# A change to a kernel

A Trainium2 kernel in raw Bass. Each change is traced through the code before it is run; then its result is given, and at the end why.

## The inputs

From the reference program:

~~~python
kernel_name = 'mk_vit_tower_d1_tok_img2048_r4_6f97e8'
~~~

The reference program's inputs, by name, type and shape:

~~~text
x: float32 [16, 256, 64, 2]
L0_tok_log_dt: float32 [256]
L0_tok_B_ri: float32 [256, 64, 2]
L0_tok_inv_A_real: float32 [256, 64]
L0_tok_A_imag: float32 [256, 64]
L0_attn_wq: float32 [512, 512]
L0_attn_wk: float32 [512, 512]
L0_attn_wv: float32 [512, 512]
L0_attn_wo: float32 [512, 512]
L0_ffn_router_w: float32 [32, 512]
L0_ffn_e_bias: float32 [32]
L0_ffn_W_gate: float32 [32, 512, 256]
L0_ffn_W_up: float32 [32, 512, 256]
L0_ffn_W_down: float32 [32, 256, 512]
L0_ffn_shared_gate: float32 [512, 512]
L0_ffn_shared_up: float32 [512, 512]
L0_ffn_shared_down: float32 [512, 512]
~~~

## The kernel

This version passes the check below. Parts that the changes do not touch are left out, as marked.

~~~python
import numpy as np
import concourse.bass as bass
from concourse import mybir
from contextlib import ExitStack
F32 = mybir.dt.float32
BF16 = mybir.dt.bfloat16
F32R = mybir.dt.float32r
I32 = mybir.dt.int32
U32 = mybir.dt.uint32
ALU = mybir.AluOpType
ACT = mybir.ActivationFunctionType
AX = mybir.AxisListType
P = 128
NB, S, D = 16, 256, 512
T = NB * S
NT = T // P
# ... lines 17 to 21 left out
START = 4
# ... lines 23 to 28 left out
def start(eng, made):
    for s in made:
        eng.sem_inc(s, START)
class Chain:
    def __init__(self, eng, sem):
        self.eng, self.sem, self.base, self.n = eng, sem, 0, 0
# ... lines 35 to 37 left out
    def wait(self):
        self.eng.wait_ge(self.sem, self.base + self.n + START)
# ... lines 40 to 42 left out
    def enter(self, i, per):
        self.outer, self.per = self.base + self.n, per
        self.base, self.n = self.outer + i * per, 0
    def leave(self, trips):
        assert self.n == self.per, (self.n, self.per)
        self.base, self.n = self.outer + self.per * trips, 0
def state_space(nc, c_in, params, h_dram):
    with ExitStack() as ctx:
        sb = lambda name, shape, dt=F32: ctx.enter_context(nc.sbuf_tensor(name, shape, dt))
# ... lines 52 to 76 left out
        def _(sp):
            start(sp, made)
            sp.dma_start(prm[:, :, :], params[:, :, :]).then_inc(prm_in, 16)
            with sp.Fori(0, NCHUNK // 2) as i:
                for u in range(2):
                    sp.wait_ge(c_free[u], i + START)
                    sp.dma_start(cin[:, u], c_in[:, bass.ds(i * (2 * JG) + u * JG, JG), :, :]).then_inc(c_loaded[u], 16)
        @block.scalar
        def _(act):
# ... lines 86 to 88 left out
            with act.Fori(0, NCHUNK // 2) as i:
                for u in range(2):
# ... lines 91 to 96 left out
                    for h2 in range(2):
                        for a in range(NHI):
                            p0 = h2 * 64 + a * NB
                            j0 = i * (2 * JG) + u * JG
                            dst = h_dram.rearrange("(c j e) d -> e c j d", c=NB, e=2)[
                                h2, :, bass.ds(j0, JG), a * LO:(a + 1) * LO]
# ... lines 103 to 106 left out
        def _(dve):
# ... lines 108 to 163 left out
            with dve.Fori(0, NCHUNK // 2) as i:
                ch.enter(i, 2 * 39)
                for u in range(2):
                    js = bass.ds(i * (2 * JG) + u * JG, JG)
# ... lines 168 to 174 left out
                    dve.sem_inc(c_free[u], 1)
# ... lines 176 to 181 left out
                    dve.sem_inc(qw_ready[u], 1)
                ch.leave(NCHUNK // 2)
        @block.tensor
        def _(pe):
            with pe.Fori(0, NCHUNK // 2) as i:
                for u in range(2):
                    pe.wait_ge(qw_ready[u], i + 1 + START)
                    pe.wait_ge(kout_ready[u], i * 4 + START)
                    pe.sem_inc(pe_turns, 1)
# ... lines 191 to 203 left out
def layernorm_stats(nc, ctx, name):
    sb = lambda n, shape: ctx.enter_context(nc.sbuf_tensor(name + n, shape, F32))
    return sb("_stat", [P, NT, 6]), sb("_mv", [P, NT, 2]), sb("_rstd", [P, NT])
def attention(nc, res, h_dram, wqkvo, rope_tab, ident_in, identb_in, mask_in, headmask_in):
    with ExitStack() as ctx:
        sb = lambda name, shape, dt=F32: ctx.enter_context(nc.sbuf_tensor(name, shape, dt))
# ... lines 210 to 267 left out
        def turns(eng, body, enter=None, leave=None):
            body(Turn("first", -1))
            with eng.Fori(0, LOOP) as i:
                if enter:
                    enter(i)
                body(Turn("loop", i))
# ... lines 274 to 287 left out
        def _(pool):
            def body(t):
                if t.projects():
# ... lines 291 to 295 left out
                    pool.sem_inc(pool_pace, 1)
# ... lines 297 to 344 left out
        def _(dve):
# ... lines 346 to 351 left out
            for k in range(NT):
# ... lines 353 to 356 left out
            for k in range(NT):
                ch.did(v.bn_aggr(mv[:, k, :], stat[:, k, :]))
            ch.wait()
            dve.sem_inc(rstd_ready, 1)
# ... lines 361 to 363 left out
            dve.sem_inc(setup, 1)
            def body(t):
                G = lambda g: t.b * NG + g
                B1 = t.b + 1
                for g in range(NG):
                    if t.attends():
# ... lines 370 to 375 left out
                        if g == 0:
                            for u in range(2):
                                n, before = t.pj(f"O{u}")
                                dve.wait_ge(pj_full[n], before + 1 + START)
                                slot = res[:, bass.ds(t.b * 2 + u, 1), :] if t.kind == "loop" else res[:, t.b * 2 + u:t.b * 2 + u + 1, :]
                                v.tensor_tensor(slot, pj[n][:, :].unsqueeze(1), slot, ALU.add).then_inc(pj_free[n], 1)
                    if g == 0 and t.projects():
                        for u in range(2):
                            k = B1 * 2 + u
                            at = (lambda a: a[:, bass.ds(k, 1)]) if t.kind == "loop" else (lambda a: a[:, k:k + 1])
                            src = res[:, bass.ds(k + 2, 1), :] if t.kind == "loop" else res[:, k + 2:k + 3, :]
# ... lines 387 to 424 left out
            with dve.Fori(0, LOOP) as i:
                ch.enter(i, NG * (3 + 1) + 4 * 3)
                body(Turn("loop", i))
# ... lines 428 to 498 left out
                            last = nc.tensor.transpose(pta[:, h, :], p0[:, h, :], ident[:])
                        last.then_inc(pta_full, 1)
                        pe.wait_ge(p_ready, G(g) * 2 + 2 + START)
                        pe.wait_ge(ptb_free, G(g) + START)
                        for h in range(GH):
                            last = nc.tensor.transpose(ptb[:, h, :], p1[:, h, 0:P], ident[:])
                        last.then_inc(ptb_full, 1)
                        pe.wait_ge(pta_free, G(g) * 2 + 1 + START)
                        for h in range(GH):
                            last = nc.tensor.transpose(pta[:, h, :], p1[:, h, P:S], ident[:])
                        last.then_inc(pta_full, 1)
                        if g == 0:
                            pe.wait_ge(vcur_ready, t.b + 1 + START)
                        pe.wait_ge(ptb_free, G(g) + 1 + START)
                        pe.wait_ge(oT_ready, G(g) + START)
                        for k in range(2):
                            if k == 1:
                                pe.wait_ge(pta_free, G(g) * 2 + 2 + START)
                            for h in range(GH):
                                rows = slice(32 * h, 32 * h + 32)
                                head = slice((g * GH + h) * DH, (g * GH + h + 1) * DH)
                                src = pt1[:, h, :] if k else pt0[:, h, :]
                                cols = slice(P, S) if k else slice(0, S)
                                mm(od[rows, 0, cols], vcur[:, k, head], src, start=(k == 0), stop=(k == 1), skip_group_check=True)
                                last = mm(od[rows, 1, cols], ones[:], src, start=False, stop=(k == 1), skip_group_check=True)
                        last.then_inc(od_full, 1)
            turns(pe, body)
            pe.wait_ge(oT_ready, NB * NG + START)
            n, before = Turn("last", NB - 1).pj("O0")
            for u in range(2):
                pe.wait_ge(pj_free[u], before + 1 + START)
                out_proj(u, u)
NE, NGRP, GE = 32, 8, 4
TOPG, TOPK = 3, 4
CAP = -(-5 * T // (4 * NE))
HALF = CAP // 2
DI = 256
ROUTE_SCALE = 2.5
PER_BLOCK = 82
FAR = 1 << 20
def feed_forward(nc, res, rw_in, bias_in, ident_in, tri_in, ones_in, iota_in, shared_w, xn_dram, table, out):
    TQ = 4
    TB = TQ * P
    NBLK = T // TB
    with ExitStack() as ctx:
        sb = lambda name, shape, dt=F32: ctx.enter_context(nc.sbuf_tensor(name, shape, dt))
        sem, made = semaphores(nc, ctx)
        rw = sb("rw", [P, NG, NE])
        rwh = sb("rwh", [P, NG, NE], F32R)
        rwl = sb("rwl", [P, NG, NE], F32R)
        bias = sb("bias", [P, NE])
        ident = sb("ident2", [P, P])
        tri = sb("tri", [P, P], BF16)
        ones = sb("ones2", [P, P], BF16)
        iota = sb("iota", [P, 3, NE])
        w = sb("w_shared", [P, 3, NG, D])
        wh = sb("wh_shared", [P, 3, NG, D], F32R)
        wl = sb("wl_shared", [P, 3, NG, D], F32R)
        stat, mv = sb("stat2", [P, TQ, 6]), sb("mv2", [P, TQ, 2])
        vare, half, rstd = sb("vare2", [P, TQ]), sb("half2", [P, TQ]), sb("rstd2", [P, TQ])
        xn = sb("xn2", [P, TQ, D])
        xh = sb("xh2", [P, NG, TB], F32R)
        xl = sb("xl2", [P, NG, TB], F32R)
        lgT = sb("lgT", [NE, TB])
        score = sb("score", [P, TQ, NE])
        sc = sb("sc", [P, TQ, NE])
        ga = sb("ga", [P, 4, TQ * NGRP])
        gs = sb("gs", [P, TQ, NGRP])
        gpick = sb("gpick", [P, 2, TQ, NGRP])
        gmask = sb("gmask", [P, TQ, NGRP])
        gcand = sb("gcand", [P, TQ, NGRP])
        best = sb("best", [P, 2, TQ])
        cand = sb("cand", [P, 2, TQ, NE])
        oh = sb("oh", [P, TOPK, TQ, NE])
        picked = sb("picked", [P, TQ, TOPK, NE])
        chosenb = sb("chosenb", [P, TQ, NE], BF16)
        place = sb("place", [P, TQ, NE])
        carry = sb("carry", [P, NE])
        wsel = sb("wsel", [P, TQ, TOPK])
        wsum = sb("wsum", [P, TQ])
# ... lines 579 to 585 stand in the diff
        hh = sb("hh", [P, NG, TB], F32R)
        hl = sb("hl", [P, NG, TB], F32R)
        ys = sb("ys", [P, 2, D])
        bank = lambda name, shape: ctx.enter_context(nc.psum_tensor(name, shape, F32))
        tp = [bank("tp0", [P, TB]), bank("tp1", [P, TB])]
        pg = [bank(f"pg{u}", [P, TB]) for u in range(2)]
        pu = [bank(f"pu{u}", [P, TB]) for u in range(2)]
        py = [bank(f"py{u}", [P, D]) for u in range(2)]
        two = lambda name: [sem(f"{name}{u}") for u in range(2)]
        small_in, w_in, w_split, chain = sem("small_in"), [sem(f"w_in{k}") for k in range(3)], sem("w_split"), sem("ffn_dve")
        wh_done, pool_set, empty_out = sem("wh_done"), sem("pool_set"), sem("empty_out")
        mv_ready, rstd_ready, xn_ready, xn_stored = sem("mv_ready"), sem("rstd_ready"), sem("xn2_ready"), sem("xn2_stored")
        tp_full, tp_free, xh_ready = two("tp_full"), two("tp_free"), sem("xh_ready")
        lgT_ready, score_ready, chosen_ready = sem("lgT_ready"), sem("score_ready"), sem("chosen_ready")
        gu_full, sg_ready, h_ready, hf_ready, hh_ready = two("gu_full"), two("sg_ready"), sem("h_ready"), two("hf_ready"), sem("hh_ready")
        py_full, py_free, ys_free = two("py_full"), two("py_free"), two("ys_free")
        slots_ready, scattered, out_stored = sem("slots_ready"), sem("scattered"), sem("out_stored")
        pace_p, pace_a = sem("ffn_pool_pace"), sem("ffn_act_pace")
        slots_out = ctx.enter_context(nc.semaphore("slots_out"))
        block = ctx.enter_context(nc.Block())
        def turns(eng, body, enter=None, leave=None):
            body("first", -1)
            with eng.Fori(0, NBLK - 1) as i:
                if enter:
                    enter(i)
                body("loop", i)
                if leave:
                    leave()
# ... lines 614 to 622 stand in the diff
            for dst, src in ((ident, ident_in), (rw, rw_in), (bias, bias_in), (tri, tri_in), (ones, ones_in), (iota, iota_in)):
                sp.dma_start(dst[:], src[:]).then_inc(small_in, 16)
            for k in range(3):
                sp.dma_start(w[:, k], shared_w[:, k]).then_inc(w_in[k], 16)
            sp.wait_ge(pool_set, 2 + START)
            sp.dma_start(table.rearrange("(p s) c -> p (s c)", p=P), empty[:]).then_inc(empty_out, 16)
            xrows = xn_dram.rearrange("(t p) d -> p t d", p=P)
            rows = out.rearrange("(t p) d -> p t d", p=P)
            def body(kind, n):
                if kind != "last":
                    sp.wait_ge(xn_ready, (n + 1) * TQ + TQ + START)
                    dst = xrows[:, bass.ds(n * TQ + TQ, TQ), :] if kind == "loop" else xrows[:, 0:TQ, :]
                    sp.dma_start(dst, xn[:]).then_inc(xn_stored, 16)
                if kind != "first":
                    for u in range(2):
                        sp.wait_ge(ys_free[u], n * 2 + 2 + START)
                    at = bass.ds(n * TQ, TQ) if kind == "loop" else slice(n * TQ, n * TQ + TQ)
                    src = bass.ds(n * TQ + 2, TQ) if kind == "loop" else slice(n * TQ + 2, n * TQ + 2 + TQ)
                    sp.dma_start(rows[:, at, :], res[:, src, :]).then_inc(out_stored, 16)
            turns(sp, body)
            sp.wait_ge(xn_stored, 16 * NBLK + START)
            sp.wait_ge(out_stored, 16 * NBLK + START)
            sp.wait_ge(empty_out, 16 + START)
        @block.gpsimd
        def _(pool):
            g = nc.gpsimd
            ev = empty[:].rearrange("p (s c) -> p s c", c=2)
# ... lines 650 to 689 stand in the diff
            mm = nc.tensor.matmul
            def exact(dst, terms):
                parts = [(a[x], b[y]) for a, b in terms for x, y in ((0, 0), (0, 1), (1, 0))]
                for m, (a, b) in enumerate(parts):
                    last = mm(dst, a, b, start=(m == 0), stop=(m == len(parts) - 1))
                return last
            def prepare(n):
                pe.wait_ge(xn_ready, n * TQ + TQ + START)
                for c in range(NG):
                    b, before = tp_use(f"x{c}", n)
                    pe.wait_ge(tp_free[b], before + START)
                    for q in range(TQ):
                        last = nc.tensor.transpose(tp[b][:, q * P:(q + 1) * P], xn[:, q, c * P:(c + 1) * P], ident[:])
                    last.then_inc(tp_full[b], 1)
            def logits(n):
                b, before = tp_use("lg", n)
                pe.wait_ge(tp_free[b], before + START)
                pe.wait_ge(tp_free[1], tp_use("x3", n)[1] + 1 + START)
                exact(tp[b][0:NE, :], [((rwh[:, c, :], rwl[:, c, :]), (xh[:, c, :], xl[:, c, :])) for c in range(NG)]
                      ).then_inc(tp_full[b], 1)
            def scores(n):
                b, before = tp_use("lt", n)
                pe.wait_ge(tp_free[b], before + START)
                pe.wait_ge(lgT_ready, n + 1 + START)
                for q in range(TQ):
                    last = nc.tensor.transpose(tp[b][:, q * NE:(q + 1) * NE], lgT[:, q * P:(q + 1) * P], ident[0:NE, 0:NE])
                last.then_inc(tp_full[b], 1)
            def count(n):
                b, before = tp_use("count", n)
                pe.wait_ge(chosen_ready, n + 1 + START)
                pe.wait_ge(tp_free[b], before + START)
                cnt = tp[b][:, 0:(TQ + 1) * NE].rearrange("p (q e) -> p q e", e=NE)
                for q in range(TQ):
                    mm(cnt[:, TQ, :], ones[:], chosenb[:, q, :], start=(q == 0), stop=(q == TQ - 1))
                mm(cnt[:, 0:TQ, :], tri[:], chosenb[:], start=True, stop=False, skip_group_check=True)
                for q in range(TQ - 1):
                    src = chosenb[:, q:q + 1, :].to_broadcast([P, TQ - 1 - q, NE])
                    last = mm(cnt[:, q + 1:TQ, :], ones[:], src, start=False, stop=(q == TQ - 2), skip_group_check=True)
                last.then_inc(tp_full[b], 1)
            def body(kind, n):
                if kind == "first":
                    prepare(0)
                    pe.wait_ge(w_split, 1 + START)
                    logits(0)
                    scores(0)
                    return
                for f in range(NG):
                    u = f % 2
                    pe.wait_ge(hf_ready[u], n * 2 + f // 2 + START)
                    if kind == "loop" and f == 0 or kind == "last":
                        pe.wait_ge(w_split, 4 + START)
                    for dst, k in ((pg, 0), (pu, 1)):
                        cols = slice(f * P, (f + 1) * P)
# ... lines 743 to 760 stand in the diff
            pe.wait_ge(small_in, 96 + START)
            turns(pe, body)
        @block.scalar
        def _(act):
            A = nc.scalar.activation
            act.wait_ge(small_in, 96 + START)
            A(rwh[:], rw[:], ACT.Copy).then_inc(wh_done, 1)
            def split_high(k):
                act.wait_ge(w_in[k], 16 + START)
                A(wh[:, k], w[:, k], ACT.Copy).then_inc(wh_done, 1)
            def prepare(n):
                for c in range(NG):
                    b, before = tp_use(f"x{c}", n)
                    act.wait_ge(tp_full[b], before + 1 + START)
                    A(xh[:, c, :], tp[b][:], ACT.Copy).then_inc(xh_ready, 1)
            def scores(n):
                b, before = tp_use("lg", n)
                act.wait_ge(tp_full[b], before + 1 + START)
                A(lgT[:], tp[b][0:NE, :], ACT.Copy).then_inc(lgT_ready, 1)
                act.wait_ge(lgT_ready, n + 1 + START)
                act.sem_inc(tp_free[b], 1)
                b, before = tp_use("lt", n)
                act.wait_ge(tp_full[b], before + 1 + START)
                A(score[:].rearrange("p q e -> p (q e)"), tp[b][:, 0:TQ * NE], ACT.Sigmoid).then_inc(score_ready, 1)
                act.wait_ge(score_ready, n + 1 + START)
                act.sem_inc(tp_free[b], 1)
            def body(kind, n):
                if kind == "first":
                    prepare(0)
                    for k in range(3):
                        split_high(k)
                    scores(0)
                    return
                for f in range(NG):
                    u = f % 2
                    act.wait_ge(hf_ready[u], n * 2 + f // 2 + START)
                    act.wait_ge(gu_full[u], n * 2 + (f // 2 + 1) + START)
                    A(sg[:, u], pg[u][:], ACT.Silu).then_inc(sg_ready[u], 1)
                    act.wait_ge(hf_ready[u], n * 2 + (f // 2 + 1) + START)
# ... lines 800 to 806 stand in the diff
                    A(ys[:, u], py[u][:], ACT.Copy).then_inc(py_free[u], 1)
                if kind == "loop":
                    scores(n + 1)
            turns(act, body)
        @block.vector
        def _(dve):
            v = nc.vector
            ch = Chain(dve, chain)
            TT = lambda o, a, b, op: ch.did(v.tensor_tensor(o, a, b, op))
            along = lambda a, m: a.unsqueeze(2).to_broadcast([P, TQ, m])
            row = lambda k, m: iota[:, k:k + 1, 0:m].to_broadcast([P, TQ, m])
            def statistics(kind, n):
                for q in range(TQ):
                    at = bass.ds(n * TQ + (TQ + q + 2), 1) if kind == "loop" else slice(q + 2, q + 3)
                    ch.did(v.bn_stats(stat[:, q, :], res[:, at, :]))
                ch.wait()
                for q in range(TQ):
                    ch.did(v.bn_aggr(mv[:, q, :], stat[:, q, :]))
                ch.wait()
                v.tensor_scalar(vare[:], mv[:, :, 1], 1e-5, None, ALU.add).then_inc(mv_ready, 1)
            def normalise(kind, n):
                dve.wait_ge(xn_stored, (n + 1) * 16 + START)
                dve.wait_ge(tp_full[1], tp_use("x3", n)[1] + 1 + START) if kind == "loop" else None
                dve.wait_ge(rstd_ready, n + 2 + START)
                for q in range(TQ):
                    at = bass.ds(n * TQ + (TQ + q + 2), 1) if kind == "loop" else slice(q + 2, q + 3)
                    v.tensor_scalar(xn[:, q:q + 1, :], res[:, at, :], mv[:, q, 0:1], rstd[:, q:q + 1],
                                    ALU.subtract, ALU.mult).then_inc(xn_ready, 1)
            def lower_x(n):
                for c in range(NG):
                    b, before = tp_use(f"x{c}", n)
                    dve.wait_ge(xh_ready, n * NG + (c + 1) + START)
                    v.tensor_tensor(xl[:, c, :], tp[b][:], xh[:, c, :].bitcast(F32), ALU.subtract).then_inc(tp_free[b], 1)
            def first_best(cand_, best_, pick, values, k, m):
                ch.step(v.tensor_reduce(best_, values, AX.X, ALU.max))
                ch.step(v.tensor_tensor(cand_, values, along(best_, m), ALU.is_equal))
                ch.step(v.tensor_tensor(cand_, cand_, row(k, m), ALU.mult))
                ch.step(v.tensor_reduce(best_, cand_, AX.X, ALU.min))
                ch.step(v.tensor_tensor(pick, row(k, m), along(best_, m), ALU.is_equal))
            four = sc[:].rearrange("p t (g m) -> p (t g) m", m=GE)
            def pick_groups(n):
                dve.wait_ge(score_ready, n + 1 + START)
                ch.step(v.tensor_tensor(sc[:], score[:], bias[:, :].unsqueeze(1).to_broadcast([P, TQ, NE]), ALU.add))
                TT(ga[:, 0], four[:, :, 0], four[:, :, 1], ALU.max)
                TT(ga[:, 1], four[:, :, 2], four[:, :, 3], ALU.max)
                TT(ga[:, 2], four[:, :, 0], four[:, :, 1], ALU.add)
                TT(ga[:, 3], four[:, :, 2], four[:, :, 3], ALU.add)
                ch.wait()
                gsf = gs[:].rearrange("p t g -> p (t g)")
                TT(gsf, ga[:, 0], ga[:, 1], ALU.add)
                TT(ga[:, 2], ga[:, 2], ga[:, 3], ALU.max)
                ch.wait()
                ch.step(v.tensor_tensor(gsf, gsf, ga[:, 2], ALU.max))
                for k in range(TOPG):
                    pick = gpick[:, k % 2] if k else gmask[:]
                    first_best(gcand[:], best[:, k % 2], pick, gs[:], 1, NGRP)
                    ch.did(v.scalar_tensor_tensor(gs[:], pick, -1e30, gs[:], ALU.mult, ALU.add))
                    if k:
                        TT(gmask[:], gmask[:], pick, ALU.add)
                    ch.wait()
                ch.step(v.tensor_tensor(four, four, gmask[:].rearrange("p t g -> p (t g)").unsqueeze(2).to_broadcast(
                    [P, TQ * NGRP, GE]), ALU.mult))
            def pick_expert(k):
                ch.wait()
                first_best(cand[:, k % 2], best[:, k % 2], oh[:, k], sc[:], 0, NE)
                ch.did(v.scalar_tensor_tensor(sc[:], oh[:, k], -1e30, sc[:], ALU.mult, ALU.add))
                TT(picked[:, :, k, :], oh[:, k], score[:], ALU.mult)
            def weigh(n):
                ch.wait()
                TT(cand[:, 0], oh[:, 0], oh[:, 1], ALU.add)
                TT(cand[:, 1], oh[:, 2], oh[:, 3], ALU.add)
                ch.wait()
                ch.did(v.tensor_reduce(wsel[:], picked[:], AX.X, ALU.add))
                v.tensor_tensor(chosenb[:], cand[:, 0], cand[:, 1], ALU.add).then_inc(chosen_ready, 1)
                ch.wait()
# ... lines 882 to 888 stand in the diff
                b, before = tp_use("count", n)
                dve.wait_ge(tp_full[b], before + 1 + START)
                cnt = tp[b][:, 0:(TQ + 1) * NE].rearrange("p (q e) -> p q e", e=NE)
                ch.step(v.tensor_tensor(place[:], cnt[:, 0:TQ], carry[:].unsqueeze(1).to_broadcast([P, TQ, NE]), ALU.add))
                v.tensor_tensor(carry[:], cnt[:, TQ], carry[:], ALU.add).then_inc(tp_free[b], 1)
                ch.did(v.tensor_scalar(cand[:, 0], place[:], float(CAP), float(FAR), ALU.is_ge, ALU.mult))
                ch.step(v.tensor_tensor(place[:], place[:], row(2, NE), ALU.add))
                ch.step(v.tensor_tensor(place[:], place[:], cand[:, 0], ALU.add))
                for k in range(TOPK):
                    TT(picked[:, :, k, :], oh[:, k], place[:], ALU.mult)
                ch.wait()
                ch.step(v.tensor_reduce(slotf[:], picked[:], AX.X, ALU.add))
                v.tensor_copy(slots[:], slotf[:]).then_inc(slots_ready, 1)
            def hidden(n, f):
                u = f % 2
                dve.wait_ge(sg_ready[u], n * 2 + (f // 2 + 1) + START)
                v.tensor_tensor(hf[:, u], pu[u][:], sg[:, u], ALU.mult).then_inc(hf_ready[u], 1)
            def lower_h(n, f):
                dve.wait_ge(hh_ready, n * NG + (f + 1) + START)
                v.tensor_tensor(hl[:, f], hf[:, f % 2], hh[:, f].bitcast(F32), ALU.subtract).then_inc(h_ready, 1)
            def body(kind, n):
                if kind == "first":
                    statistics(kind, n)
                    normalise(kind, n)
                    dve.wait_ge(small_in, 96 + START)
                    dve.wait_ge(wh_done, 1 + START)
                    v.tensor_tensor(rwl[:], rw[:], rwh[:].bitcast(F32), ALU.subtract).then_inc(w_split, 1)
                    lower_x(0)
                    for k in range(3):
                        dve.wait_ge(wh_done, k + 2 + START)
                        v.tensor_tensor(wl[:, k], w[:, k], wh[:, k].bitcast(F32), ALU.subtract).then_inc(w_split, 1)
                    return
                hidden(n, 0)
                if kind == "loop":
                    statistics(kind, n)
# ... lines 924 to 944 stand in the diff
                ch.enter(i, PER_BLOCK)
                body("loop", i)
                ch.leave(NBLK - 1)
            body("last", NBLK - 1)
def experts(nc, gate_in, up_in, down_in, ident_in, xn_dram, table, out):
    NI = DI // P
    R = 4
    with ExitStack() as ctx:
        sb = lambda name, shape, dt=F32: ctx.enter_context(nc.sbuf_tensor(name, shape, dt))
        sem, made = semaphores(nc, ctx)
        ident = sb("ident4", [P, P])
        wg = sb("wg", [P, R, NG, DI])
        wu = sb("wu", [P, R, NG, DI])
        wd = sb("wd", [P, R, NI, D])
        wdh = sb("wdh", [P, 2, NI, D], F32R)
        wdl = sb("wdl", [P, 2, NI, D], F32R)
        tab = sb("tab", [2 * NE, HALF, 2])
        tokens = sb("tokens", [HALF, 2 * NE], I32)
        weight = sb("weight", [HALF, 2 * NE])
        xtok = sb("xtok", [HALF, R, 2], I32)
        ytok = sb("ytok", [HALF, R, 2], I32)
        xg = sb("xg", [HALF, R, 2, D])
        xT = sb("xTe", [P, 2, NG, CAP])
        sg = sb("sge", [P, 2, NI, CAP])
        hf = sb("hfe", [P, 2, NI, CAP])
        hh = sb("hhe", [P, 2, NI, CAP], F32R)
        hl = sb("hle", [P, 2, NI, CAP], F32R)
        y = sb("y", [HALF, R, 2, D])
        bank = lambda name, shape: ctx.enter_context(nc.psum_tensor(name, shape, F32))
        px = [bank(f"px{k}", [P, 2, CAP]) for k in range(2)]
        pg = [bank(f"peg{k}", [P, NI, CAP]) for k in range(2)]
        pu = [bank(f"peu{k}", [P, NI, CAP]) for k in range(2)]
        py = [bank(f"pey{k}", [P, D]) for k in range(2)]
        ident_loaded, cleared = sem("ident_loaded"), sem("cleared")
        tab_loaded, tab_turned, tab_ready = sem("tab_loaded"), sem("tab_turned"), sem("tab_ready")
        gu_loaded, d_loaded = [[sem(f"{name}{k}") for k in range(R)] for name in ("gu_loaded", "d_loaded")]
        x_full, xT_ready, gu_full, sg_ready = sem("x_full"), sem("xT_ready"), sem("egu_full"), sem("esg_ready")
        hf_ready, hh_ready, h_ready = sem("ehf_ready"), sem("ehh_ready"), sem("eh_ready")
        wdh_ready, wd_ready = sem("wdh_ready"), sem("wd_ready")
        y_full, y_ready, y_done = sem("ey_full"), sem("ey_ready"), sem("ey_done")
        x_loaded, y_added = [[ctx.enter_context(nc.semaphore(f"{name}{k}")) for k in range(R)]
                             for name in ("x_loaded", "y_added")]
        xpicked, ypicked = sem("xpicked"), sem("ypicked")
        pace = sem("expert_pace")
        block = ctx.enter_context(nc.Block())
        class Expert:
            def __init__(self, i, c):
                self.i, self.c, self.n = i, c, i * R + c
                self.slot, self.turn = c % R, i + c // R
                self.half = c % 2
            def ahead(self, k):
                return Expert(self.i, self.c + k)
            def columns(self):
                return bass.ds(self.i * (2 * R) + 2 * self.c, 2)
        def each(eng, body, first, last):
            turns = (last - first) // R
            with eng.Fori(0, turns) as i:
                for k in range(R):
                    body(Expert(i, first + k))
            for c in range(first + turns * R, last):
                body(Expert(0, c))
        @block.sync
        def _(sp):
            start(sp, made)
            sp.dma_start(tab[:], table.rearrange("(g s) c -> g s c", s=HALF)).then_inc(tab_loaded, 16)
            sp.dma_start(ident[:], ident_in[:]).then_inc(ident_loaded, 16)
            def load(e):
                k, at = e.slot, bass.ds(e.n, 1)
                sp.wait_ge(gu_full, e.n - R + 1 + START)
                sp.dma_start(wg[:, k:k + 1], gate_in[:, at]).then_inc(gu_loaded[k], 16)
                sp.dma_start(wu[:, k:k + 1], up_in[:, at]).then_inc(gu_loaded[k], 16)
                sp.wait_ge(wd_ready, e.n - R + 1 + START)
                sp.dma_start(wd[:, k:k + 1], down_in[:, at]).then_inc(d_loaded[k], 16)
            each(sp, load, 0, NE)
        @block.gpsimd
        def _(pool):
            g = nc.gpsimd
            pool.wait_ge(cleared, 1 + START)
            pool.wait_ge(tab_ready, 2 + START)
            def gather(e):
                k = e.slot
                pool.wait_ge(x_full, e.n - R + 1 + START)
                pool.sem_inc(pace, 1)
                g.tensor_copy(xtok[:, k], tokens[:, e.columns()]).then_inc(xpicked, 1)
                pool.wait_ge(xpicked, e.n + 1 + START)
                pool.sem_inc(pace, 1)
                for h in range(2):
                    g.indirect_dma_start(xg[:, k, h, :], None, xn_dram[:, :],
                                         bass.IndirectOffsetOnAxis(xtok[:, k, h:h + 1].bitcast(U32), 0),
                                         bounds_check=T - 1, oob_is_err=False).then_inc(x_loaded[k], 16)
            def add(e, first=False):
                k = e.slot
                if not first:
                    last = e.ahead(-1)
                    pool.wait_ge(y_added[last.slot], last.turn * 32 + 32)
                    pool.sem_inc(y_done, 1)
                pool.wait_ge(y_ready, e.n + 1 + START)
                pool.sem_inc(pace, 1)
                g.tensor_copy(ytok[:, k], tokens[:, e.columns()]).then_inc(ypicked, 1)
                pool.wait_ge(ypicked, e.n + 1 + START)
                pool.sem_inc(pace, 1)
                for h in range(2):
                    g.indirect_dma_start(out[:, :], bass.IndirectOffsetOnAxis(ytok[:, k, h:h + 1].bitcast(U32), 0),
                                         y[:, k, h, :], None, bounds_check=T - 1, oob_is_err=False,
# ... lines 1049 to 1112 left out
        def _(act):
# ... lines 1114 to 1124 left out
            def scale(e):
                act.wait_ge(y_done, e.n - R + 1 + START)
                act.wait_ge(y_full, e.n + 1 + START)
                act.sem_inc(pace, 1)
                for h in range(2):
                    last = A(y[:, e.slot, h, :], py[h][0:HALF, :], ACT.Copy,
                             scale=weight[:, bass.ds(e.i * (2 * R) + (2 * e.c + h), 1)])
# ... lines 1132 to 1168 left out
def build(nc, c_in, params, wqkvo, rope_tab, ident_in, identb_in, mask_in, headmask_in, rw_in, bias_in,
# ... lines 1170 to 1172 left out
    table = nc.dram_tensor("slot_table", (NE * CAP, 2), F32, kind="Internal").ap()
    state_space(nc, c_in, params, h_dram)
    with ExitStack() as ctx:
        sb = lambda name, shape, dt=F32: ctx.enter_context(nc.sbuf_tensor(name, shape, dt))
        res = sb("res", [P, 2 + NT, D])
        attention(nc, res, h_dram, wqkvo, rope_tab, ident_in, identb_in, mask_in, headmask_in)
        feed_forward(nc, res, rw_in, bias_in, ident_in, tri_in, ones_in, iota_in, shared_w, xn_dram, table, out)
    experts(nc, gate_in, up_in, down_in, ident_in, xn_dram, table, out)
def kernel(x, L0_tok_log_dt, L0_tok_B_ri, L0_tok_inv_A_real, L0_tok_A_imag, L0_attn_wq, L0_attn_wk, L0_attn_wv,
# ... lines 1182 to 1214 left out
    iota = np.broadcast_to(np.stack([e - NE, e - NGRP, e * CAP]), (P, 3, NE))
    ins = {
        "c_in": c_in, "params": params, "wqkvo": wqkvo, "rope": rope, "ident": ident, "identb": ident.astype(bf),
        "mask": mask, "headmask": headmask, "rw": rw, "ebias": ebias, "tri": tri, "ones": np.ones((P, P), bf),
        "iota": iota, "shared_w": shared_w, "gate": experts_lay(L0_ffn_W_gate), "up": experts_lay(L0_ffn_W_up),
# ... lines 1220 to 1231 left out
~~~

## The check

Each version is built for the chip and then run in the instruction-level simulator with its race detector on. The run must end, and the outputs must be finite and agree with the reference within bounds. A version can fail by a data race, a semaphore race, a deadlock, NaN or inf, wrong values, a read of memory that it has not written, or a refusal by the build. The simulator fills memory that was never written with NaN and refuses most reads of bytes that still belong to an earlier tile.

## Change 1, to the kernel above

~~~diff
--- before.py
+++ after.py
@@ -579,7 +579,7 @@
         slotf = sb("slotf", [P, TQ, TOPK])
         slots = sb("slots", [P, TQ, TOPK], I32)
         tw = sb("tw", [P, TQ, TOPK, 2])
-        tok = sb("tok", [P, NT], I32)
+        tok = sb("tok", [P, NT + TQ], I32)
         empty = sb("empty", [P, 2 * NE * CAP // P])
         sg = sb("sg", [P, 2, TB])
         hf = sb("hf", [P, 2, TB])
@@ -614,9 +614,11 @@
             body("last", NBLK - 1)
         def tp_use(name, n):
             if name == "count":
-                return 0, n * 4 + 3
+                return 0, n * 4 + (3 if isinstance(n, int) else 6)
             k = ["x0", "x1", "x2", "x3", "lg", "lt"].index(name)
-            return k % 2, (n * 4 if k % 2 == 0 else n * 3) + k // 2
+            if k % 2:
+                return 1, n * 3 + k // 2
+            return 0, k // 2 if isinstance(n, int) else n * 4 + (k // 2 - 1)
         @block.sync
         def _(sp):
             start(sp, made)
@@ -650,40 +652,40 @@
             g.memset(ev[:, :, 0], float(FAR)).then_inc(pool_set, 1)
             g.memset(ev[:, :, 1], 0.0).then_inc(pool_set, 1)
             g.memset(half[:], -0.5).then_inc(pool_set, 1)
-            g.iota(tok[:], [[P, NT]], base=0, channel_multiplier=1).then_inc(pool_set, 1)
-            pool.wait_ge(pool_set, 4 + START)
+            g.memset(slots[:], FAR).then_inc(pool_set, 1)
+            g.memset(tw[:], 0.0).then_inc(pool_set, 1)
+            g.iota(tok[:], [[P, NT + TQ]], base=-TB, channel_multiplier=1).then_inc(pool_set, 1)
+            pool.wait_ge(pool_set, 6 + START)
+            def scatter(kind, n, tks, before):
+                pool.wait_ge(slots_ready, n + 1 + START)
+                if kind == "loop":
+                    pool.sem_inc(pace_p, 1)
+                for k in range(TOPK):
+                    g.tensor_copy(tw[:, :, k, 0], tks).then_inc(pool_set, 1)
+                pool.wait_ge(pool_set, 6 + TOPK + before * TOPK + START)
+                pool.wait_ge(empty_out, 16 + START)
+                for q in range(TQ):
+                    for k in range(TOPK):
+                        g.indirect_dma_start(
+                            table[:, :], bass.IndirectOffsetOnAxis(slots[:, q, k:k + 1].bitcast(U32), 0),
+                            tw[:, q, k, :], None, bounds_check=NE * CAP - 1, oob_is_err=False).then_inc(slots_out, 16)
+                pool.wait_ge(slots_out, before * (16 * TQ * TOPK) + 16 * TQ * TOPK)
+                pool.sem_inc(scattered, 1)
             def body(kind, n):
                 if kind != "last":
                     pool.wait_ge(mv_ready, n + 2 + START)
                     pool.sem_inc(pace_p, 1)
                     g.tensor_tensor(rstd[:], vare[:], half[:], ALU.pow).then_inc(rstd_ready, 1)
                 if kind != "first":
+                    scatter(kind, n - 1, tok[:, bass.ds(n * TQ, TQ)] if kind == "loop" else tok[:, n * TQ:n * TQ + TQ], n)
                     for q in range(TQ):
                         u = q % 2
                         pool.wait_ge(py_free[u], n * 2 + (q // 2 + 1) + START)
                         pool.sem_inc(pace_p, 1)
                         at = bass.ds(n * TQ + (q + 2), 1) if kind == "loop" else slice(n * TQ + q + 2, n * TQ + q + 3)
                         g.tensor_tensor(res[:, at, :], ys[:, u:u + 1, :], res[:, at, :], ALU.add).then_inc(ys_free[u], 1)
-                    pool.wait_ge(slots_ready, n + 1 + START)
-                    if n is NBLK - 1 or kind == "loop":
-                        pool.sem_inc(pace_p, 1)
-                    tks = tok[:, bass.ds(n * TQ, TQ)] if kind == "loop" else tok[:, n * TQ:n * TQ + TQ]
-                    for k in range(TOPK):
-                        g.tensor_copy(tw[:, :, k, 0], tks).then_inc(pool_set, 1)
-                    pool.wait_ge(pool_set, 4 + TOPK + n * TOPK + START)
-                    if kind == "loop":
-                        pool.sem_inc(pace_p, 1)
-                    else:
-                        pool.wait_ge(empty_out, 16 + START)
-                    if kind == "loop":
-                        pool.wait_ge(empty_out, 16 + START)
-                    for q in range(TQ):
-                        for k in range(TOPK):
-                            g.indirect_dma_start(
-                                table[:, :], bass.IndirectOffsetOnAxis(slots[:, q, k:k + 1].bitcast(U32), 0),
-                                tw[:, q, k, :], None, bounds_check=NE * CAP - 1, oob_is_err=False).then_inc(slots_out, 16)
-                    pool.wait_ge(slots_out, n * (16 * TQ * TOPK) + 16 * TQ * TOPK)
-                    pool.sem_inc(scattered, 1)
+                if kind == "last":
+                    scatter(kind, n, tok[:, NT:NT + TQ], NBLK)
             turns(pool, body)
         @block.tensor
         def _(pe):
@@ -743,18 +745,18 @@
                         last = exact(dst[u][:], [((wh[:, k, c, cols], wl[:, k, c, cols]), (xh[:, c, :], xl[:, c, :]))
                                                  for c in range(NG)])
                     last.then_inc(gu_full[u], 1)
+                if kind == "loop":
+                    prepare(n + 1)
                 pe.wait_ge(h_ready, n * NG + NG + START)
                 for q in range(TQ):
                     u = q % 2
-                    if q == 1:
+                    if q == 3:
                         count(n)
-                        if kind == "loop":
-                            prepare(n + 1)
                     pe.wait_ge(py_free[u], n * 2 + q // 2 + START)
                     cols = slice(q * P, (q + 1) * P)
                     exact(py[u][:], [((hh[:, f, cols], hl[:, f, cols]), (wh[:, 2, f, :], wl[:, 2, f, :])) for f in range(NG)]
                           ).then_inc(py_full[u], 1)
-                    if kind == "loop" and q == 2:
+                    if kind == "loop" and q == 1:
                         logits(n + 1)
                 if kind == "loop":
                     scores(n + 1)
@@ -800,7 +802,7 @@
                     A(hh[:, f], hf[:, u], ACT.Copy).then_inc(hh_ready, 1)
                 for q in range(TQ):
                     u = q % 2
-                    if q == 1 and kind == "loop":
+                    if q == 0 and kind == "loop":
                         prepare(n + 1)
                     act.wait_ge(ys_free[u], n * 2 + q // 2 + START)
                     act.wait_ge(py_full[u], n * 2 + (q // 2 + 1) + START)
@@ -882,7 +884,7 @@
                 ch.step(v.tensor_reduce(wsum[:], wsel[:], AX.X, ALU.add))
                 ch.step(v.tensor_scalar(wsum[:], wsum[:], 1e-20, None, ALU.add))
                 ch.step(v.reciprocal(wsum[:], wsum[:]))
-                dve.wait_ge(scattered, n + START)
+                dve.wait_ge(scattered, n + 1 + START)
                 ch.step(v.tensor_tensor(wsel[:], wsel[:], wsum[:].unsqueeze(2).to_broadcast([P, TQ, TOPK]), ALU.mult))
                 ch.did(v.tensor_scalar(tw[:, :, :, 1], wsel[:], ROUTE_SCALE, None, ALU.mult))
             def give_slots(n):
@@ -924,21 +926,21 @@
                 pick_groups(n)
                 lower_h(n, 0)
                 hidden(n, 1)
+                if kind == "loop":
+                    normalise(kind, n)
                 pick_expert(0)
-                pick_expert(1)
                 lower_h(n, 1)
                 hidden(n, 2)
-                if kind == "loop":
-                    normalise(kind, n)
+                pick_expert(1)
                 pick_expert(2)
-                pick_expert(3)
                 lower_h(n, 2)
                 hidden(n, 3)
-                weigh(n)
                 lower_h(n, 3)
-                give_slots(n)
                 if kind == "loop":
                     lower_x(n + 1)
+                pick_expert(3)
+                weigh(n)
+                give_slots(n)
             ch.did(v.memset(carry[:], 0.0))
             body("first", -1)
             with dve.Fori(0, NBLK - 1) as i:
~~~

### Trace

1. The diff, in order.
   - `tok` grows from NT to NT+TQ columns (32 to 36), 16 bytes more per partition.
   - `tp_use` renumbers the uses of bank `tp0`. `count` becomes n*4+6 in the loop and x0/x2/lg become n*4+(k//2-1). Bank `tp1` keeps n*3+k//2.
   - Pool adds memsets of `slots` and `tw` and an iota base of -TB. The `pool_set` totals move from 4 to 6. The scatter moves one block later, with an extra scatter after the last block.
   - PE: `prepare(n+1)` moves ahead of the `h_ready` wait, `logits(n+1)` goes after q=1, and `count(n)` goes before q=3.
   - ACT: `prepare(n+1)` moves to q=0.
   - DVE: `weigh` waits for `scattered` n+1. `normalise`, the `pick_expert` calls, `lower_x`, `weigh` and `give_slots` change places.

2. `tok`: iota gives column j the value 128*j + p - 512. Trip n=1 scatters block 0 from `tok[:, 4:8]`, which holds 0+p, 128+p and so on, correct for block 0. The last body (n=7) takes `tok[:, 28:32]` for block 6, then `tok[:, NT:NT + TQ]` = 32:36 for block 7. The index stays within 36 columns. The values match the blocks.

3. Does the trip n=0 scatter read unwritten bytes or write the table? It passes n-1 = -1, so `slots_ready` is waited at 0+START, met at once. `slots` was filled by `g.memset(slots[:], FAR)` and `tw` by `g.memset(tw[:], 0.0)`, both counted before `pool.wait_ge(pool_set, 6 + START)`. The slots are 1048576, above NE*CAP-1 = 32*160-1 = 5119, and `oob_is_err=False` drops them. All bytes read are written.

4. Scatter counts: six setup increments, then four copies per scatter. The wait is 6+4+before*4, so before=0 gives 10 and before=8 gives 42, equal to 6+9*4. `slots_out` is waited at 256 for before=0 and 2304 for before=8, equal to nine scatters of 16 DMAs at 16. The counts agree.

5. Can DVE overwrite `tw` or `slots` while a scatter reads them? In body n, `dve.wait_ge(scattered, n + 1 + START)` precedes the `tw` write and `give_slots`. By then the dummy and the scatters of blocks 0 to n-1 have incremented n+1 times in all. Every scatter reading the old contents has completed, and the pool memsets precede the first increment. That hazard is closed by this wait.

6. Pool order against DVE for n=0: rstd needs `mv_ready` 2, which comes from `statistics` after `hidden(n, 0)`. The dummy scatter needs `empty_out`. Then `scattered` is 1 and `weigh(0)` can pass. There is no cycle through `scattered`.

7. Bank `tp0` numbering against PE issue order. The first body uses x0(0), x2(0), lg(0), numbered 0, 1, 2. Trip n=0 uses x0(1), x2(1), lg(1), count(0), and the formulas give 3, 4, 5 and 6. Trip n=1 gives 7, 8, 9 and 10. Last: count(7) = 7*4+3 = 31, after 3+7*4 = 31 earlier uses. The numbering matches the issue order, so each `before` demands that all earlier users have released the bank.

8. Does `prepare(1)` on PE progress in trip n=0? `xn_ready` is waited at 8, and DVE reaches `normalise` after `hidden(n, 1)`. All four gate/up groups are issued on PE before `prepare`, so the hidden steps do not depend on it. x0(1) needs `tp_free[0]` 3, supplied by x0(0), x2(0) and lg(0). x2(1) needs 4, supplied by `lower_x(1)` after `lower_h(n, 3)`. ACT's `prepare(n + 1)` at q=0 follows its f loop, as required. After `lower_x(1)`, `tp_free[0]` is 5 above START.

9. PE then passes `h_ready` 4 and issues q=0 and q=1, giving `py_full[0]`=1 and `py_full[1]`=1. `logits(1)` needs `tp_free[0]` 5 and `tp_free[1]` at x3(1)+1 = 3+1+1 = 5. `tp_free[1]` has x1(0), x3(0), lt(0), x1(1), x3(1) = 5. Both are met, so lg(1) fills bank 0. PE q=2 needs `py_free[0]` 1, which ACT supplies at q=0.

10. At q=3 PE runs `count(0)` first. `chosen_ready` 1 arrives from `weigh(0)`. Next is `pe.wait_ge(tp_free[b], before + START)` with before=6. Who supplies the sixth increment? Releases so far: x0(0), x2(0), lg(0), x0(1), x2(1), which is five. The count's own release in `give_slots` comes only after count has filled the bank. The missing one is lg(1), and its only release is in ACT `scores(n)`: `act.sem_inc(tp_free[b], 1)` after the copy to `lgT`.

11. Where does ACT reach `scores(1)`? The printed loop does the four q turns, each with `act.wait_ge(py_full[u], n * 2 + (q // 2 + 1) + START)`, and only after the loop `if kind == "loop": scores(n + 1)`. At q=3, n=0, u=1 the wait is for `py_full[1]` 2. PE has given one, at q=1. The second comes from the `exact(py[u][:], ...)` of q=3, which stands after `count(n)` in PE's program. So PE waits for ACT's release of lg(1), and ACT waits for PE's q=3 result.

12. Could another increment break the cycle? The printed increments on `tp_free[0]` are `lower_x` (two per block), `scores` (one) and `give_slots` (one). `give_slots(0)` waits for `tp_full[0]` at before+1 = 7, which count(0) must supply, so DVE stops there too. Pool waits for `py_free[1]` 2 at q=3 and SP for `ys_free[1]` 2. Nobody supplies the sixth release. The old order had count(n) before lg(n+1) on the bank, so that dependency was absent.

13. Is the cycle a matter of timing? No. The wait values are fixed, and each engine stops at its own wait whatever the speed of the others. It occurs at n=0, the first loop trip.

14. Weighing: the delayed scatter, the `tok` offset and the bank numbering are consistent. The fault is that count(n) now follows lg(n+1) on `tp0` and precedes q=3, while ACT frees lg(n+1) only after q=3. The forecast is that the feed-forward stage stops in its first loop trip on every schedule, before the last block or the outputs are complete.

Verdict before the run: it deadlocks (chance of passing: 2 in 100).

### Result

The version deadlocked.

~~~text
DeadlockException: Deadlock detected!
simulate(): machine quiescent with 42 timeline(s) still parked — deadlock:
  core 0 I-2391: parked on SemWait { wait: SyncWait { sync_type: semaphore, id: 171, ant_name: Some("py_free1"), wait_mode: sem_ge_reg, wait_value: None, wait_reg: Some("Pool_tmp_2377") }, receive_overhead_ns: 8 }
  core 0 I-2791: parked on SemWait { wait: SyncWait { sync_type: semaphore, id: 154, ant_name: Some("tp_free0"), wait_mode: sem_ge_reg, wait_value: None, wait_reg: Some("PE_tmp_2788") }, receive_overhead_ns: 29 }
~~~

## Trying a fix

Steps 10 to 12 found it: the PE wait on `tp_free0` is `count(0)` wanting 6, and the Pool wait on `py_free1` fits q=3. Moving `count(n)` behind q=3 but before PE's `scores(n + 1)` frees ACT and keeps the bank numbering.

~~~diff
--- before.py
+++ after.py
@@ -751,6 +751,4 @@
                 for q in range(TQ):
                     u = q % 2
-                    if q == 3:
-                        count(n)
                     pe.wait_ge(py_free[u], n * 2 + q // 2 + START)
                     cols = slice(q * P, (q + 1) * P)
@@ -759,4 +757,5 @@
                     if kind == "loop" and q == 1:
                         logits(n + 1)
+                count(n)
                 if kind == "loop":
                     scores(n + 1)
~~~

PE issues q=3 without the count, so ACT finishes its turns and releases lg(1), the sixth increment. Bank order stays x0, x2, lg, count. PE's `scores(n + 1)` still follows `chosen_ready`, so ACT cannot overwrite `score` before `pick_expert(3)` has read it. The remaining risk is a race in the delayed scatter or the reordered DVE steps that the deadlock hid; the traced waits cover those. Chance of passing: 88 in 100.

The patched version passed the check.

The passing run confirms the cause: with `count(n)` behind q=3 and no other line changed, the run ends. The patch cures the fault. It gives up part of the change, the count ahead of q=3, so the count now follows all four products on PE. Releasing lg(n+1) on ACT ahead of its q=3 turn is another place to mend. The patched version was not run on a chip.

## Why change 1 failed

The rule comes from the code: `pe.wait_ge(tp_free[b], before + START)` in `count(n)` needs every earlier use of `tp0` released, and such a release must not wait on work that PE issues later. Before the change `count(n)` preceded lg(n+1) on the bank, so no release that `count(n)` needed came after ACT's last turn of the same trip.

A chip would hang too, since the values are fixed by the code; the Trainium skill's page on debugging hangs lists unsatisfiable semaphore waits as a cause. Chip not run.

The trace in hindsight. The forecast was right. Steps 10 and 11 decided it, and both hold. Step 12 also holds: it named Pool's wait on `py_free[1]`, which the message shows. The patched version keeps the delayed scatter, the `tok` offset and the bank numbering, and its pass supports steps 2 to 5 and 7. No deciding step rested on a left-out line.

To carry over. When uses of a shared buffer, such as a PSUM bank, are reordered on the producing engine, recount the releases that each use now needs, and check that none of those releases waits, directly or through another engine, on work the producer places after that use.
